# A change to a kernel

A Trainium2 kernel in raw Bass. Each change is traced through the code before it is run; then its result is given, and at the end why.

## The inputs

From the reference program:

~~~python
kernel_name = 'mk_hybrid_d1_jaxref_r8_1d917c'
~~~

The reference program's inputs, by name, type and shape:

~~~text
L0_attn_a_hidden_states: float32 [8, 512, 128]
L0_attn_a_Wq: float32 [128, 128]
L0_attn_a_Wk: float32 [128, 128]
L0_attn_a_Wv: float32 [128, 128]
L0_attn_a_Wb: float32 [128, 4]
L0_attn_a_conv_q_w: float32 [128, 4]
L0_attn_a_conv_k_w: float32 [128, 4]
L0_attn_a_conv_v_w: float32 [128, 4]
L0_attn_a_fir_short_w: float32 [4, 32, 3]
L0_attn_a_fir_long_w: float32 [4, 32, 63]
L0_attn_a_mlp_w1: float32 [160, 256]
L0_attn_a_mlp_b1: float32 [256]
L0_attn_a_mlp_w2: float32 [256, 16]
L0_attn_a_mlp_b2: float32 [16]
L0_attn_a_gate_log_temp: float32 [4]
L0_attn_a_o_norm_w: float32 [32]
L0_attn_a_Wo: float32 [128, 128]
L0_attn_b_wqkv: float32 [3072, 128]
L0_attn_b_wo: float32 [128, 1024]
L0_attn_b_q_norm_w: float32 [64]
L0_attn_b_k_norm_w: float32 [64]
L0_ffn_CB: float32 [128, 128]
L0_ffn_SCB: float32 [128]
L0_ffn_bias: float32 [128]
~~~

## The kernel

This version passes the check below. Parts that the changes do not touch are left out, as marked.

~~~python
from contextlib import ExitStack
import numpy as np
import concourse.bass as bass
from concourse import mybir
F32 = mybir.dt.float32
F16 = mybir.dt.float16
BF16 = mybir.dt.bfloat16
ALU = mybir.AluOpType
ACT = mybir.ActivationFunctionType
AX = mybir.AxisListType
P = 128
B, L, H = 8, 512, 128
TILES = B * L // P
NH, DK = 4, 32
CH = 32
# ... lines 16 to 22 left out
FS, FL = 3, 63
# ... lines 24 to 26 left out
        self.sem, self.per = sem, per
    def at(self, it, k=None):
        return it * self.per + (self.per if k is None else k)
class Chain:
    def __init__(self, sem, per):
        self.sem, self.per, self.k = sem, per, 0
# ... lines 33 to 35 left out
def delta_phase(nc, d, keep):
    with ExitStack() as ctx:
        def sb(name, shape, dt=F32):
            return ctx.enter_context(nc.sbuf_tensor(name, shape, dt))
# ... lines 40 to 47 left out
        pre = [sb(f"pre_{n}", [H, PAIR, CONV - 1 + L]) for n in "qkv"]
        con = [sb(f"con_{n}", [H, PAIR, L]) for n in "qkv"]
        vpad = sb("vpad", [H, PAIR, FS - 1 + L])
        fir = sb("fir", [H, PAIR, L])
# ... lines 52 to 57 left out
        X = sb("X", [P, CH, CH])
# ... lines 59 to 76 left out
        wqkv, wb, cw, fsw, ident, blk, causal = (keep[n] for n in ("wqkv", "wb", "cw", "fsw", "ident", "blk", "causal"))
# ... lines 78 to 139 left out
        def _(pool):
# ... lines 141 to 146 left out
            def front(it):
                for i in range(2):
                    pool.wait_ge(inv_ready.sem, inv_ready.at(it, i + 1))
                    nc.gpsimd.tensor_tensor(sq[:, i, :].rearrange("p (g c) -> p g c", c=DK), ss[:, i].unsqueeze(2).broadcast_to([P, PT * NH, DK]),
                                            zero[:, 0:1].unsqueeze(2).broadcast_to([P, PT * NH, DK]), ALU.add).then_inc(wide_ready.sem, 1)
# ... lines 152 to 160 left out
        def _(act):
# ... lines 162 to 164 left out
            def front(it):
# ... lines 166 to 168 left out
                def turned():
                    act.wait_ge(xT_ps.sem, xT_ps.at(it))
                    nc.scalar.activation(xT[:], ps47[:, 0:2].rearrange("p a b -> p (a b)"), ACT.Copy).then_inc(xT_ready.sem, 1)
                def projected(i):
                    act.wait_ge(proj_ps.sem, proj_ps.at(it, i + 1))
                    nc.scalar.activation(pre[i][:, :, CONV - 1:], (ps47[:, 2:4], ps47[:, 0:2])[i % 2], ACT.Copy).then_inc(pre_ready.sem, 1)
# ... lines 175 to 177 left out
                def silu(i):
                    act.wait_ge(con_ready.sem, con_ready.at(it, i + 1))
                    dst = vpad[:, :, FS - 1:] if i == 2 else con[i][:]
                    nc.scalar.activation(dst, con[i][:], ACT.Silu).then_inc(silu_ready.sem, 1)
# ... lines 182 to 184 left out
                def root(i):
                    act.wait_ge(ss_ps.sem, ss_ps.at(it, i + 1))
                    nc.scalar.activation(ss[:, i], ps23[:, 1, 64 * i + 64:64 * i + 64 + PT * NH], ACT.Sqrt, bias=keep["eps6"][:, 0:1]).then_inc(norm_ready.sem, 1)
# ... lines 188 to 190 left out
            def main(it, more):
                if more:
                    load(it + 1)
                nxt = front(it + 1) if more else []
                act.wait_ge(normed.sem, normed.at(it, 1))
                nc.scalar.activation(WQ[:, :, 1, :], con[0][:].rearrange("p s (n c) -> p (s n) c", c=CH), ACT.Copy).then_inc(qk_ready.sem, 1)
                act.wait_ge(normed.sem, normed.at(it, 2))
                nc.scalar.activation(kT[:], con[1][:].rearrange("p s n -> p (s n)"), ACT.Copy).then_inc(qk_ready.sem, 1)
                act.wait_ge(tok_ps.sem, tok_ps.at(it, 1))
                nc.scalar.activation(v_tok[:, bass.ds(it * PT, PT), :], ps23[:].rearrange("p a (b c) -> p (a b) c", c=H), ACT.Copy).then_inc(tok_out.sem, 1)
                act.wait_ge(tok_ps.sem, tok_ps.at(it, 3))
                nc.scalar.activation(fs_tok[:, bass.ds(it * PT, PT), :], ps23[:].rearrange("p a (b c) -> p (a b) c", c=H), ACT.Copy).then_inc(tok_out.sem, 1)
                for hf in range(2):
                    act.wait_ge(UW_ps.sem, UW_ps.at(it, hf + 1))
                    for w in range(2):
                        nc.scalar.activation(
                            UW[:, 4 * hf:4 * hf + 4, w, :].rearrange("p t (h c) -> p t h c", h=NH),
                            ps47[:, 2 * hf:2 * hf + 2].rearrange("p a (t h w c) -> p (a t) h w c", h=NH, w=2, c=DK)[:, :, :, w, :],
                            ACT.Copy).then_inc(UW_ready.sem, 1)
                act.wait_ge(UWT_ps.sem, UWT_ps.at(it, 1))
                nc.scalar.activation(uT[:], ps01[:].rearrange("p a b -> p (a b)"), ACT.Copy).then_inc(UWT_ready.sem, 1)
                act.wait_ge(UWT_ps.sem, UWT_ps.at(it, 2))
                nc.scalar.activation(WQ[:, :, 0, :], ps23[:].rearrange("p a (x c) -> p (a x) c", c=CH), ACT.Copy).then_inc(UWT_ready.sem, 1)
                for n in range(STEPS):
                    act.wait_ge(u2_ready.sem, u2_ready.at(it, n + 1))
                    nc.scalar.activation(
                        qsT[:].rearrange("p (s x) -> p s x", s=PAIR)[:, :, n * CH:(n + 1) * CH],
                        ps01[:, n % 2, 0:PAIR * 64].rearrange("p (s x) -> p s x", s=PAIR)[:, :, 32:64], ACT.Copy).then_inc(qs_ready.sem, 1)
                    after(n, nxt)
                act.wait_ge(u2t_ps.sem, u2t_ps.at(it))
                nc.scalar.activation(u2tok.rearrange("p a b -> p (a b)"), ps01[:].rearrange("p a b -> p (a b)"), ACT.Copy).then_inc(u2t_ready.sem, 1)
                act.wait_ge(qst_ps.sem, qst_ps.at(it))
                nc.scalar.activation(qstok.rearrange("p a b -> p (a b)"), ps23[:].rearrange("p a b -> p (a b)"), ACT.Copy).then_inc(qst_ready.sem, 1)
# ... lines 224 to 230 left out
        def _(dve):
# ... lines 232 to 240 left out
            def front(it):
                def moments():
# ... lines 243 to 251 left out
                    nc.vector.tensor_scalar(rstd[:], mv[:, :, 1], EPS_LN, None, ALU.add).then_inc(std_ready.sem, 1)
# ... lines 253 to 258 left out
                def taps(i, js):
                    for j in js:
                        w = cw[:, i, j:j + 1]
                        if j == 0:
                            dve.wait_ge(pre_ready.sem, pre_ready.at(it, i + 1))
                            front_chain(nc.vector.tensor_scalar(con[i][:], pre[i][:, :, j:j + L], w, None, ALU.mult), it)
                        else:
                            ins = nc.vector.scalar_tensor_tensor(con[i][:], pre[i][:, :, j:j + L], w, con[i][:], ALU.mult, ALU.add)
# ... lines 267 to 270 left out
                def short_fir():
                    dve.wait_ge(silu_ready.sem, silu_ready.at(it, 3))
                    for j in range(FS):
                        w = fsw[:, j:j + 1]
                        if j == 0:
                            front_chain(nc.vector.tensor_scalar(fir[:], vpad[:, :, j:j + L], w, None, ALU.mult), it)
                        else:
                            ins = nc.vector.scalar_tensor_tensor(fir[:], vpad[:, :, j:j + L], w, fir[:], ALU.mult, ALU.add)
# ... lines 279 to 294 left out
            def main(it, more):
                nxt = front(it + 1) if more else []
# ... lines 297 to 314 left out
                nc.vector.memset(X[:], 0.0).then_inc(dv.sem, 1)
# ... lines 316 to 319 left out
                chain(nc.vector.memset(X[:].rearrange("p a b -> p (a b)")[:, 0:CH * CH:CH + 1], 1.0), it)
                for j in range(CH - 1):
                    r, c = CH - 1 - j, j + 1
                    t3 = tmp[:, 0:r * c].rearrange("p (r c) -> p r c", c=c)
                    chain(nc.vector.tensor_tensor(t3, A[:, j, j + 1:].unsqueeze(2).broadcast_to([P, r, c]),
                                                  X[:, j:j + 1, 0:c].broadcast_to([P, r, c]), ALU.mult), it)
                    chain(nc.vector.tensor_tensor(X[:, j + 1:, 0:c], X[:, j + 1:, 0:c], t3, ALU.subtract), it)
                for c in range(4):
                    q = slice(CH * c, CH * c + CH)
                    last = nc.vector.transpose(TT[q, :, CH * c:CH * c + CH].rearrange("p b i -> p i b"), X[q, :, :])
# ... lines 330 to 363 left out
                nc.vector.tensor_tensor(d_tok[:, bass.ds(it * PT, PT), :], ps01[:].rearrange("p a (b c) -> p (a b) c", c=H),
                                        qstok, ALU.add).then_inc(o_ready.sem, 1)
# ... lines 366 to 376 left out
        def _(pe):
            pe.wait_ge(cleared.sem, 7)
            def front(it):
                def turn():
                    pe.wait_ge(xn_ready.sem, xn_ready.at(it))
                    for t in range(PT):
                        last = nc.tensor.transpose(ps47[:, t // 4, P * (t % 4):P * (t % 4) + P], xn[:, t, :], ident[:])
                    last.then_inc(xT_ps.sem, 1)
                def project(i):
# ... lines 386 to 389 left out
                    for s in range(PAIR):
                        last = nc.tensor.matmul((ps47[:, 2 + s], ps47[:, s])[i % 2], wqkv[:, i, :], xT[:, s * L:(s + 1) * L], start=True, stop=True)
# ... lines 392 to 405 left out
                def widen(i):
                    pe.wait_ge(wide_ready.sem, wide_ready.at(it, i + 1))
                    pe.wait_ge(pre_ready.sem, pre_ready.at(it, 2 if i == 0 else 3))
                    for t in range(PT):
                        last = nc.tensor.transpose(ps47[:, 2 * i + t // 4, P * (t % 4):P * (t % 4) + P], sq[:, i, t * P:(t + 1) * P], ident[:])
# ... lines 411 to 413 left out
            def main(it, more):
                nxt = front(it + 1) if more else []
                pe.wait_ge(silu_ready.sem, silu_ready.at(it, 3))
                pe.wait_ge(norm_ready.sem, norm_ready.at(it, 2))
                for t in range(PT):
                    last = nc.tensor.transpose(ps23[:, t // 4, P * (t % 4):P * (t % 4) + P], vpad[:, t // 4, FS - 1 + P * (t % 4):FS - 1 + P * (t % 4) + P], ident[:])
                last.then_inc(tok_ps.sem, 1)
                pe.wait_ge(qk_ready.sem, qk_ready.at(it, 2))
                for t in range(PT):
                    last = nc.tensor.transpose(ps01[:, t // 4, P * (t % 4):P * (t % 4) + P], kT[:, t * P:(t + 1) * P], ident[:])
# ... lines 424 to 436 left out
                for t in range(PT):
                    last = nc.tensor.transpose(ps23[:, t // 4, P * (t % 4):P * (t % 4) + P], fir[:, t // 4, P * (t % 4):P * (t % 4) + P], ident[:])
# ... lines 439 to 450 left out
                for w, ps in enumerate((ps01, ps23)):
                    for t in range(PT):
                        last = nc.tensor.transpose(ps[:, t // 4, P * (t % 4):P * (t % 4) + P], UW[:, t, w, :], ident[:])
# ... lines 454 to 457 left out
                nc.tensor.matmul(ps23[:, 0, 0:PAIR * DK], ident[:], zero[:], start=True, stop=False, skip_group_check=True)
# ... lines 459 to 474 left out
                for t in range(PT):
                    last = nc.tensor.transpose(ps01[:, t // 4, P * (t % 4):P * (t % 4) + P], u2T[:, t * P:(t + 1) * P], ident[:])
                last.then_inc(u2t_ps.sem, 1)
                pe.wait_ge(S_ready.sem, S_ready.at(it))
                for t in range(PT):
                    last = nc.tensor.transpose(ps23[:, t // 4, P * (t % 4):P * (t % 4) + P], qsT[:, t * P:(t + 1) * P], ident[:])
                last.then_inc(qst_ps.sem, 1)
                if more:
# ... lines 483 to 505 left out
HA, DH = 16, 64
T4 = L // P
MH = 256
EPS_RMS = 1e-6
UNITS = HA * T4
def fir_phase(nc, d, keep, loads):
# ... lines 512 to 514 left out
    with ExitStack() as ctx:
# ... lines 516 to 520 left out
        ps = [ctx.enter_context(nc.psum_tensor(f"fir_ps{i}", [P, TILES, G], F32)) for i in range(2)]
# ... lines 522 to 543 left out
        def _(pe):
            for n in range(2 * B):
# ... lines 546 to 564 left out
        def _(dve):
            for b in range(B):
# ... lines 567 to 577 left out
        def _(act):
            for n in loads:
                act.dma_start(keep[n][:], d[n]).then_inc(weights_in.sem, 16)
            for b in range(B):
                act.wait_ge(turned.sem, 2 * b + 2)
                act.wait_ge(copied.sem, 2 * b + 1)
                last = nc.scalar.activation(windows[1][:, T4 * b:T4 * b + T4, :], turn_ps[:, (2 * b + 1) % 4], ACT.Copy)
                if b < B - 1:
# ... lines 586 to 588 left out
            with act.Fori(0, GROUPS // 2) as it:
                for i in range(2):
                    act.wait_ge(fir_ps.sem, it * 2 + i + 1)
                    nc.scalar.activation(fl_tok[:, :, bass.ds((it * 2 + i) * G, G)], ps[i][:], ACT.Copy).then_inc(fir_free.sem, 1)
# ... lines 593 to 595 left out
class Normer:
    def __init__(self, nc, ctx, name, norms, steps, ident, still, eps, z=None):
        def sb(part, shape):
            return ctx.enter_context(nc.sbuf_tensor(f"{name}_{part}", shape, F32))
        def signal(part, per):
            return Signal(ctx.enter_context(nc.semaphore(f"{name}_{part}")), per)
        self.nc, self.ident, self.still, self.eps = nc, ident, still, eps
# ... lines 603 to 638 left out
    def scalar(self, act, it, n):
        for s in range(GROUP):
            act.wait_ge(self.aggregated.sem, self.aggregated.at(it, GROUP * n + s + 1))
            self.nc.scalar.activation(self.std[:, s], self.mv[:, s, :, 1], ACT.Sqrt, bias=self.eps[:, 0:1]).then_inc(self.std_ready.sem, 1)
    def scalar_out(self, act, it, n, s, dst, bank):
        act.wait_ge(self.zT_ps.sem, self.zT_ps.at(it, GROUP * n + s + 1))
        self.nc.scalar.activation(dst, bank[:], ACT.Copy).then_inc(self.zT_ready.sem, 1)
    def tensor(self, pe, it, n, s, bank):
        pe.wait_ge(self.z_ready.sem, self.z_ready.at(it, GROUP * n + s + 1))
        for t in range(T4):
            last = self.nc.tensor.transpose(bank[:, t * P:(t + 1) * P], self.z[:, s, t, :], self.ident[:])
# ... lines 650 to 652 left out
def gate_phase(nc, d, keep):
    with ExitStack() as ctx:
        def sb(name, shape, dt=F32):
            return ctx.enter_context(nc.sbuf_tensor(name, shape, dt))
        def signal(name, per):
            return Signal(ctx.enter_context(nc.semaphore(name)), per)
        K = keep
        ident, v_tok, d_tok, fs_tok, fl_tok, x_all = (K[n] for n in ("ident", "v_tok", "d_tok", "fs_tok", "fl_tok", "x_all"))
        x_new, zT_all = v_tok, d_tok
        TH = T4 * NH
        zT = sb("zT", [H, GROUP, L])
        cen = sb("cen", [P, GROUP, 4, T4 * H])
        br = sb("br", [P, GROUP, T4, 2, 4 * NH])
        sT = sb("sT", [32, GROUP, L])
        hT = sb("hT", [P, GROUP, 2, L])
# ... lines 668 to 673 left out
        ps = [[ctx.enter_context(nc.psum_tensor(f"gps{s}{i}", [P, 512], F32)) for i in range(2)] for s in range(GROUP)]
        N = Normer(nc, ctx, "gn", 3, 15 * GROUP, ident, K["still"], K["eps5"], z=hT[:, :, 0].rearrange("p s (t c) -> p s t c", t=T4))
# ... lines 676 to 727 left out
        def _(pool):
            with pool.Fori(0, B // GROUP) as it:
# ... lines 730 to 732 left out
                for s in range(GROUP):
# ... lines 734 to 738 left out
                    nc.gpsimd.tensor_tensor(cen[:, s, 0], cen[:, s, 0], cen[:, s, 1], ALU.add).then_inc(firs_mixed.sem, 1)
                for s in range(GROUP):
                    pool.wait_ge(x_mixed.sem, x_mixed.at(it, s + 1))
                    nc.gpsimd.tensor_tensor(xb[:, s], tiles(x_all, it, s), K["bias"][:].unsqueeze(1).broadcast_to([P, T4, H]), ALU.add).then_inc(xb_ready.sem, 1)
                round_over(pool, it)
        @block.scalar
        def _(act):
            with act.Fori(0, B // GROUP) as it:
# ... lines 747 to 760 left out
                for s in range(GROUP):
                    act.wait_ge(sT_ps.sem, sT_ps.at(it, s + 1))
                    nc.scalar.activation(sT[:, s], ps[s][1][0:32, :], ACT.Copy).then_inc(sT_ready.sem, 1)
                for s in range(GROUP):
                    for m in range(2):
                        act.wait_ge(h_ps.sem, h_ps.at(it, 2 * s + m + 1))
                        nc.scalar.activation(hT[:, s, m, :], ps[s][m][:], ACT.Gelu, bias=K["b1"][:, m:m + 1]).then_inc(h_ready.sem, 1)
                for s in range(GROUP):
                    act.wait_ge(lg_ready.sem, lg_ready.at(it, s + 1))
                    nc.scalar.activation(lg[:, s], lg[:, s], ACT.Exp).then_inc(e_ready.sem, 1)
# ... lines 771 to 773 left out
                for s in range(GROUP):
                    act.wait_ge(mvar_ready.sem, mvar_ready.at(it, s + 1))
                    nc.scalar.activation(rr[:, s], rr[:, s], ACT.Sqrt, bias=K["eps5"][:, 0:1], scale=1.0 / DK).then_inc(mstd.sem, 1)
                for s in range(GROUP):
                    act.wait_ge(oT_ps.sem, oT_ps.at(it, s + 1))
                    nc.scalar.activation(oT[:, s], ps[s][1][:], ACT.Copy).then_inc(oT_ready.sem, 1)
# ... lines 780 to 787 left out
        def _(dve):
            with dve.Fori(0, B // GROUP) as it:
# ... lines 790 to 793 left out
                for s in range(GROUP):
                    for j in range(4):
                        last = nc.vector.tensor_reduce(stat(s, 0, j), by_head4(SRCS[j], it, s), AX.X, ALU.add)
# ... lines 797 to 805 left out
                for s in range(GROUP):
                    for j in range(4):
                        dve.wait_ge(sqr_ready.sem, sqr_ready.at(it, 4 * s + j + 1))
                        last = nc.vector.tensor_reduce(stat(s, 1, j), heads4(cen[:, s, j]), AX.X, ALU.add)
# ... lines 810 to 819 left out
                for s in range(GROUP):
                    N.need(dve, it, done[s])
                    done[s] = N.step(nc.vector.tensor_reduce(lgm[:, s], lg[:, s], AX.X, ALU.max))
# ... lines 823 to 825 left out
                for s in range(GROUP):
                    dve.wait_ge(e_ready.sem, e_ready.at(it, s + 1))
                    done[s] = N.step(nc.vector.tensor_reduce(lgm[:, s], lg[:, s], AX.X, ALU.add))
# ... lines 829 to 834 left out
                for s in range(GROUP):
                    dve.wait_ge(w_ready.sem, w_ready.at(it, s + 1))
                    for j, dst in ((2, mix[:, s]), (3, cen[:, s, 2])):
                        last = nc.vector.tensor_tensor(heads(dst), by_head(SRCS[j], it, s), lg[:, s, :, j:j + 1].broadcast_to([P, TH, DK]), ALU.mult)
                    done[s] = N.step(last)
                for s in range(GROUP):
                    N.need(dve, it, done[s])
                    done[s] = N.step(nc.vector.tensor_tensor(mix[:, s], mix[:, s], cen[:, s, 2], ALU.add))
                for s in range(GROUP):
                    N.need(dve, it, done[s])
                    dve.wait_ge(firs_mixed.sem, firs_mixed.at(it, s + 1))
                    nc.vector.tensor_tensor(mix[:, s], mix[:, s], cen[:, s, 0], ALU.add).then_inc(mix_ready.sem, 1)
                for s in range(GROUP):
                    dve.wait_ge(msq_ready.sem, msq_ready.at(it, s + 1))
                    nc.vector.tensor_reduce(rr[:, s], heads(cen[:, s, 3]), AX.X, ALU.add).then_inc(mvar_ready.sem, 1)
# ... lines 850 to 855 left out
                for s in range(GROUP):
                    dve.wait_ge(wo_ps.sem, wo_ps.at(it, s + 1))
                    nc.vector.tensor_tensor(xs(s), xs(s), ps[s][0][:].rearrange("p (t c) -> p t c", t=T4), ALU.add).then_inc(x_mixed.sem, 1)
                dve.wait_ge(x_mixed.sem, x_mixed.at(it))
                N.vector(dve, it, 1, xs)
                for s in range(GROUP):
                    dve.wait_ge(ff_ps.sem, ff_ps.at(it, s + 1))
                    dve.wait_ge(xb_ready.sem, xb_ready.at(it, s + 1))
                    nc.vector.tensor_tensor(tiles(x_new, it, s), xb[:, s], ps[s][0][:].rearrange("p (t c) -> p t c", t=T4), ALU.add).then_inc(ff_done.sem, 1)
# ... lines 865 to 869 left out
        def _(pe):
            with pe.Fori(0, B // GROUP) as it:
# ... lines 872 to 874 left out
                for s in range(GROUP):
                    pe.wait_ge(br_ready.sem, br_ready.at(it, s + 1))
                    for t in range(T4):
                        last = nc.tensor.transpose(ps[s][1][0:32, t * P:(t + 1) * P], br[:, s, t].rearrange("p m x -> p (m x)"), ident[:])
# ... lines 879 to 884 left out
                for s in range(GROUP):
                    pe.wait_ge(h_ready.sem, h_ready.at(it, 2 * s + 2))
                    for t in range(T4):
                        dst = ps[s][0][:, 16 * t:16 * t + 16]
                        nc.tensor.matmul(dst, K["ones"][0:1, :], K["b2"][0:1, :], start=True, stop=False)
                        for m in range(2):
                            last = nc.tensor.matmul(dst, hT[:, s, m, t * P:(t + 1) * P], K["w2"][:, m, :], start=False, stop=m == 1)
                    last.then_inc(lg_ps.sem, 1)
                for s in range(GROUP):
                    pe.wait_ge(on_ready.sem, on_ready.at(it, s + 1))
                    for t in range(T4):
                        last = nc.tensor.transpose(ps[s][1][:, t * P:(t + 1) * P], mix[:, s, t * P:(t + 1) * P], ident[:])
# ... lines 897 to 912 left out
def last_phase(nc, d, keep):
    with ExitStack() as ctx:
        def sb(name, shape, dt=F32):
            return ctx.enter_context(nc.sbuf_tensor(name, shape, dt))
# ... lines 917 to 919 left out
        zT = sb("lzT", [H, GROUP, L])
        xb = sb("lxb", [P, GROUP, T4, H])
        ps = [[ctx.enter_context(nc.psum_tensor(f"lps{s}{i}", [P, 512], F32)) for i in range(2)] for s in range(GROUP)]
        N = Normer(nc, ctx, "ln", 1, 2 * GROUP, K["ident"], K["still"], K["eps5"])
# ... lines 924 to 935 left out
        def _(pool):
            with pool.Fori(0, B // GROUP) as it:
                for s in range(GROUP):
                    nc.gpsimd.tensor_tensor(xb[:, s], tiles(x_all, it, s), K["bias"][:].unsqueeze(1).broadcast_to([P, T4, H]), ALU.add).then_inc(xb_ready.sem, 1)
                round_over(pool, it)
        @block.scalar
        def _(act):
            with act.Fori(0, B // GROUP) as it:
# ... lines 944 to 949 left out
            act.wait_ge(stored.sem, 16 * (B // GROUP))
        @block.vector
        def _(dve):
            with dve.Fori(0, B // GROUP) as it:
                N.vector(dve, it, 0, lambda s: tiles(x_all, it, s))
                for s in range(GROUP):
                    dve.wait_ge(ff_ps.sem, ff_ps.at(it, s + 1))
                    dve.wait_ge(xb_ready.sem, xb_ready.at(it, s + 1))
                    nc.vector.tensor_tensor(tiles(x_all, it, s), xb[:, s], ps[s][1][:].rearrange("p (t c) -> p t c", t=T4), ALU.add).then_inc(ff_done.sem, 1)
# ... lines 959 to 961 left out
        def _(pe):
            with pe.Fori(0, B // GROUP) as it:
# ... lines 964 to 971 left out
def attention_phase(nc, keep):
    with ExitStack() as ctx:
        def sb(name, shape, dt=F32):
            return ctx.enter_context(nc.sbuf_tensor(name, shape, dt))
        def signal(name, per):
            return Signal(ctx.enter_context(nc.semaphore(name)), per)
        K = keep
        ident, x_all, zT_all = K["ident"], K["v_tok"], K["d_tok"]
        HH = HA // 2
        W = HH * DH
        zT = sb("azT", [H, L])
        V = K["fs_tok"][:].rearrange("p (g t a) c -> p g t (a c)", g=2, t=T4)
        ra = K["fl_tok"][:].rearrange("p (n a) c -> p n (a c)", n=2 * T4)
        rb = sb("rb", [P, 2, W])
        sqb = sb("sqb", [P, 2, W])
        ss = sb("ss", [P, 2 * T4, HH])
        kTh = sb("kTh", [P, 2, HH // 2, L], F16)
        kTl = sb("kTl", [P, 2, HH // 2, L], F16)
        qTh = sb("qTh", [P, 2, HH, L], F16)
# ... lines 991 to 998 stand in the diff
        S_BANK, PT_BANK, O_BANK, Q_BANK = ps[0:3], ps[3:5], ps[5:7], ps[7]
        OT_BANK = O_BANK[1]
        z0 = ctx.enter_context(nc.semaphore("z0"))
        z_in = signal("az_in", 1)
        proj = signal("proj", 12)
        sq_done = signal("sq_done", 8)
        v_done = signal("v_done", 4)
        ss_done = signal("ss_done", 8)
        rms_done = signal("rms_done", 1)
        inv_done = signal("inv_done", 1)
        rot_done = signal("rot_done", 8)
        add_done = signal("add_done", 8)
        rope_done = signal("rope_done", 8)
        tr_ps = signal("tr_ps", 8)
        hi_done = signal("hi_done", 8)
        lo_done = signal("lo_done", 8)
        s_ps = signal("s_ps", UNITS)
        max_done = signal("max_done", UNITS)
        p_done = signal("p_done", UNITS)
        pt_ps = signal("pt_ps", UNITS)
        pt_done = [signal("pt_done_dve", UNITS - HA), signal("pt_done_act", HA)]
        o_ps = signal("mo_ps", UNITS)
        rs_done = signal("rs_done", HA)
        o_done = signal("mo_done", HA)
        ot_ps = signal("ot_ps", HA // 2)
        ot_done = signal("ot_done", HA // 2)
        y_ps = signal("y_ps", HA // 2)
        x_done = signal("x_done", HA // 2)
        block = ctx.enter_context(nc.Block())
# ... lines 1028 to 1034 stand in the diff
        LAST_SUM = len(KQ) - 1
        def units_held(e):
            kind, n = EVENTS[e]
            return 1 if kind == "v" or kind == "t" and KQ[n][1] == "k" else 2
        AT_UNIT = [sum(units_held(b) for b in range(e)) for e in range(len(EVENTS))]
        assert AT_UNIT[-1] < HALF
        def beside(u):
            return [e for e in range(len(EVENTS)) if AT_UNIT[e] == u % HALF]
        @block.gpsimd
        def _(pool):
            nc.gpsimd.memset(qTh[:], 0.0).then_inc(z0, 1)
            nc.gpsimd.memset(qTl[:], 0.0).then_inc(z0, 1)
            def rope(st):
                for n in range(len(KQ)):
                    pool.wait_ge(rot_done.sem, rot_done.at(st, n + 1))
                    nc.gpsimd.tensor_tensor(ra[:, n], ra[:, n], rb[:, n % 2], ALU.add).then_inc(add_done.sem, 1)
                pool.wait_ge(add_done.sem, add_done.at(st))
                pool.wait_ge(inv_done.sem, inv_done.at(st))
                for n in range(len(KQ)):
                    a3 = ra[:, n].rearrange("p (h c) -> p h c", c=DH)
                    nc.gpsimd.tensor_tensor(a3, a3, ss[:, n].unsqueeze(2).broadcast_to([P, HH, DH]), ALU.mult).then_inc(rope_done.sem, 1)
            rope(0)
            with pool.Fori(0, B - 1) as it:
                rope(it * 2 + 1)
                rope(it * 2 + 2)
            rope(2 * B - 1)
        @block.scalar
        def _(act):
            act.wait_ge(z0, 2)
            def load_z(n):
                nc.scalar.activation(zT[:], zT_all[:, bass.ds(n * T4, T4), :].rearrange("p t c -> p (t c)"), ACT.Copy).then_inc(z_in.sem, 1)
            def event(st, g, e):
                kind, n = EVENTS[e]
                if kind == "p":
                    act.wait_ge(proj.sem, proj.at(st, e + 1))
                    if n >= 2:
                        act.wait_ge(ss_done.sem, ss_done.at(st, n - 1))
                    nc.scalar.activation(sqb[:, n % 2], Q_BANK[:], ACT.Square).then_inc(sq_done.sem, 1)
                elif kind == "v":
                    act.wait_ge(proj.sem, proj.at(st, e + 1))
                    nc.scalar.activation(V[:, g, n], Q_BANK[:], ACT.Copy).then_inc(v_done.sem, 1)
                else:
                    act.wait_ge(tr_ps.sem, tr_ps.at(st, n + 1))
                    src = Q_BANK[:].rearrange("p (a t) -> p a t", t=P)
                    t, m = KQ[n]
                    ts = slice(t * P, t * P + P)
                    if m == "k":
                        nc.scalar.activation(kTh[:, g, :, ts], src, ACT.Copy).then_inc(hi_done.sem, 1)
                    else:
                        nc.scalar.activation(qTh[0:DH, g, 0::2, ts], src[0:DH], ACT.Copy)
                        nc.scalar.activation(qTh[DH:P, g, 1::2, ts], src[DH:P], ACT.Copy).then_inc(hi_done.sem, 1)
            def root(st):
                act.wait_ge(ss_done.sem, ss_done.at(st))
                nc.scalar.activation(ss[:], ss[:], ACT.Sqrt, bias=K["eps6"][:, 0:1], scale=1.0 / DH).then_inc(rms_done.sem, 1)
            def ot(it, g):
                act.wait_ge(ot_ps.sem, ot_ps.at(it, g + 1))
                if g >= 2:
                    act.wait_ge(y_ps.sem, y_ps.at(it, g - 1))
                nc.scalar.activation(OT[:, g % 2, :], OT_BANK[:], ACT.Copy).then_inc(ot_done.sem, 1)
            def widest_out(it, h):
# ... lines 1095 to 1109 stand in the diff
                            event(st, g, e)
                        if u % HALF == AT_UNIT[LAST_SUM] + 2:
# ... lines 1112 to 1136 stand in the diff
            def event(st, g, e):
                kind, n = EVENTS[e]
                if kind == "v":
                    return
                t, m = KQ[n]
                if kind == "p":
                    tab = K["rope"][:, 0 if m == "k" else 1, t]
                    b4 = Q_BANK[:].rearrange("p (h w c) -> p h w c", w=2, c=DH // 2)
                    r4 = rb[:, n % 2].rearrange("p (h w c) -> p h w c", w=2, c=DH // 2)
                    dve.wait_ge(sq_done.sem, sq_done.at(st, n + 1))
                    nc.vector.tensor_tensor(ra[:, n].rearrange("p (h c) -> p h c", c=DH), Q_BANK[:].rearrange("p (h c) -> p h c", c=DH),
                                            tab[:, 0:1].broadcast_to([P, HH, DH]), ALU.mult)
                    if n >= 2:
                        dve.wait_ge(add_done.sem, add_done.at(st, n - 1))
                    nc.vector.tensor_tensor(r4[:, :, 0], b4[:, :, 1], tab[:, 1:2, 0:32].broadcast_to([P, HH, 32]), ALU.mult)
                    nc.vector.tensor_tensor(r4[:, :, 1], b4[:, :, 0], tab[:, 1:2, 32:64].broadcast_to([P, HH, 32]), ALU.mult).then_inc(rot_done.sem, 1)
                else:
                    dve.wait_ge(hi_done.sem, hi_done.at(st, n + 1))
                    src = Q_BANK[:].rearrange("p (a t) -> p a t", t=P)
                    ts = slice(t * P, t * P + P)
                    if m == "k":
                        nc.vector.tensor_tensor(kTl[:, g, :, ts], src, kTh[:, g, :, ts], ALU.subtract).then_inc(lo_done.sem, 1)
                    else:
                        nc.vector.tensor_tensor(qTl[0:DH, g, 0::2, ts], src[0:DH], qTh[0:DH, g, 0::2, ts], ALU.subtract)
                        nc.vector.tensor_tensor(qTl[DH:P, g, 1::2, ts], src[DH:P], qTh[DH:P, g, 1::2, ts], ALU.subtract).then_inc(lo_done.sem, 1)
            def sums(st, e):
                kind, n = EVENTS[e]
                if kind == "p":
                    nc.vector.tensor_reduce(ss[:, n], sqb[:, n % 2].rearrange("p (h c) -> p h c", c=DH), AX.X, ALU.add).then_inc(ss_done.sem, 1)
            def inverse_rms(st):
                dve.wait_ge(rms_done.sem, rms_done.at(st))
                nc.vector.reciprocal(ss[:], ss[:]).then_inc(inv_done.sem, 1)
            def pt_out(it, u):
                w = P * (UN[u][1] + 1)
# ... lines 1171 to 1177 stand in the diff
            def o_out(it, h):
                dve.wait_ge(rs_done.sem, rs_done.at(it, h + 1))
                dve.wait_ge(o_ps.sem, o_ps.at(it, T4 * h + T4))
                if h >= 4:
                    dve.wait_ge(ot_ps.sem, ot_ps.at(it, h // 2 - 1))
                nc.vector.tensor_tensor(O[:, h // 2 % 2, :, DH * (h % 2):DH * (h % 2) + DH], O_BANK[h % 2][:, 0:T4 * DH].rearrange("p (t c) -> p t c", t=T4),
                                        rs[:, h % 2].unsqueeze(2).broadcast_to([P, T4, DH]), ALU.mult).then_inc(o_done.sem, 1)
            def add(it, g):
                dve.wait_ge(y_ps.sem, y_ps.at(it, g + 1))
                if g:
# ... lines 1188 to 1210 stand in the diff
                            for e in beside(u - 1):
# ... lines 1212 to 1229 stand in the diff
            order = {"q": 0, "k": 1, "v": 2}
            def event(st, g, e):
                kind, n = EVENTS[e]
                if e:
                    before, b = EVENTS[e - 1]
                    if before == "p":
                        pe.wait_ge(rot_done.sem, rot_done.at(st, b + 1))
                    elif before == "v":
                        pe.wait_ge(v_done.sem, v_done.at(st, b + 1))
                    else:
                        pe.wait_ge(lo_done.sem, lo_done.at(st, b + 1))
                if kind == "t":
                    pe.wait_ge(rope_done.sem, rope_done.at(st, n + 1))
                    for a in range(HH // 2):
                        last = nc.tensor.transpose(Q_BANK[:, a * P:(a + 1) * P], ra[:, n, a * P:(a + 1) * P], ident[:])
                    last.then_inc(tr_ps.sem, 1)
                else:
                    t, m = KQ[n] if kind == "p" else (n, "v")
                    c0 = order[m] * HA * DH + g * W
# ... lines 1249 to 1260 stand in the diff
                nc.tensor.matmul(dst[:, 0:w], qTh[:, g, hh, ts], kTl[:, g, hh // 2, 0:w], start=False, stop=True).then_inc(s_ps.sem, 1)
            def turn_p(it, u):
                pe.wait_ge(p_done.sem, p_done.at(it, u + 1))
                if u >= 2:
# ... lines 1265 to 1271 stand in the diff
                sem, value = transposed(it, u)
                pe.wait_ge(sem, value)
                if i == 0 and h >= 2:
                    pe.wait_ge(o_done.sem, o_done.at(it, h - 1))
                if i == 0 and h % 2 and h >= 3:
# ... lines 1277 to 1283 stand in the diff
                pe.wait_ge(o_done.sem, o_done.at(it, 2 * g + 2))
                for t in range(T4):
                    last = nc.tensor.transpose(OT_BANK[:, t * P:(t + 1) * P], O[:, g % 2, t, :], ident[:])
                last.then_inc(ot_ps.sem, 1)
            def out_product(it, g):
                pe.wait_ge(ot_done.sem, ot_done.at(it, g + 1))
# ... lines 1290 to 1310 stand in the diff
                        if i == 0:
# ... lines 1312 to 1330 stand in the diff
            return ctx.enter_context(nc.sbuf_tensor(name, shape, dt))
        def load_all(names, sem):
            with nc.Block() as block:
                @block.sync
                def _(sp):
                    for n in names:
                        sp.dma_start(keep[n][:], d[n]).then_inc(sem, 16)
                    sp.wait_ge(sem, 16 * len(names))
        def loaded(names_shapes, stack):
            for n, shape in names_shapes.items():
                keep[n] = stack.enter_context(nc.sbuf_tensor(n, shape, F32))
            return list(names_shapes)
        keep = {}
        loaded(dict(ident=[P, P], anti=[P, 2 * P], eps6=[P, 1], eps5=[P, 1], still=[P, GROUP + 1]), ctx)
        loaded(dict(v_tok=[P, TILES, H], d_tok=[P, TILES, H], fs_tok=[P, TILES, H]), ctx)
        with ExitStack() as own:
            names = loaded(dict(wqkv=[H, 3, H], wb=[H, NH], cw=[H, 3, CONV], fsw=[H, FS], blk=[P, P], causal=[P, P]), own)
            load_all(["ident", "anti", "eps6", "eps5"] + names, own.enter_context(nc.semaphore("first_in")))
            delta_phase(nc, d, keep)
        names = loaded(dict(fl_tok=[P, TILES, H], bias=[P, H], cbT=[H, H], wqkvT=[H, 3 * HA * DH], woT=[P, HA // 2, H], rope=[P, 2, T4, 2, DH]), ctx)[1:]
        for n in ("identb", "maskb"):
            keep[n] = ctx.enter_context(nc.sbuf_tensor(n, [P, P], BF16))
        with ExitStack() as own:
            names += loaded(dict(x_all=[P, TILES, H], b1=[P, 2], b2=[1, 16], w1x=[H, MH], w1s=[32, MH], w2=[P, 2, 16], ones=[1, P], wo_a=[H, H],
                                 scb=[P, H], onorm=[H, 1], rtemp=[P, 16], mask=[P, P], nw=[P, 2, 2, DH]), own)
# ... lines 1356 to 1360 left out
def tables(nc, K, ctx):
# ... lines 1362 to 1365 left out
    with nc.Block() as block:
        @block.scalar
        def _(act):
            act.wait_ge(step, 2)
            nc.scalar.activation(t[:, 1], t[:, 0], ACT.Exp, scale=-1.0).then_inc(expd, 1)
# ... lines 1371 to 1373 left out
        def _(dve):
# ... lines 1375 to 1382 left out
            chain(nc.vector.tensor_scalar(t[:, 1], t[:, 1], 1.0, None, ALU.add))
            dve.wait_ge(expd, 2)
            chain(nc.vector.scalar_tensor_tensor(g[:], g[:], 0.0, t[:, 2], ALU.max, ALU.add))
            chain(nc.vector.tensor_scalar(g[:], g[:], 1e-4, None, ALU.add))
# ... lines 1387 to 1390 left out
            for w in range(2):
                chain(nc.vector.tensor_tensor(K["rope"][:, w], K["rope"][:, w], K["nw"][:, w].unsqueeze(1).broadcast_to([P, T4, 2, DH]), ALU.mult))
            q_table = K["rope"][:, 1].rearrange("p t w c -> p (t w c)")
            chain(nc.vector.tensor_scalar(q_table, q_table, DH ** -0.5, None, ALU.mult))
            chain(nc.vector.tensor_copy(K["identb"][:], K["ident"][:]))
            chain(nc.vector.tensor_copy(K["maskb"][:], K["mask"][:]))
def layouts(a):
# ... lines 1398 to 1402 left out
    angles = np.arange(L, dtype=f)[:, None] * (f(1.0) / f(10000.0) ** (np.arange(0, DH, 2, dtype=f) / f(DH)))
    cos, sin = np.cos(angles).astype(f), np.sin(angles).astype(f)
    turn = np.stack([np.concatenate([cos, cos], 1), np.concatenate([-sin, sin], 1)], 1)
    turn = turn.reshape(T4, P, 2, DH).transpose(1, 0, 2, 3)
# ... lines 1407 to 1411 left out
    return dict(
        x=a[q + "hidden_states"].reshape(B * L, H),
        wqkv=np.stack([a[q + "Wq"], a[q + "Wk"], a[q + "Wv"]], 1), wb=a[q + "Wb"],
        cw=np.stack([a[q + f"conv_{n}_w"] for n in "qkv"], 1), fsw=a[q + "fir_short_w"].reshape(H, FS),
        ident=np.eye(P, dtype=f), anti=(k[:, None] + np.arange(2 * P)[None, :] == P + P // 2 - 1).astype(f), blk=same.astype(f), causal=(same & (k[:, None] <= k[None, :])).astype(f),
# ... lines 1417 to 1420 left out
        ones=np.ones((1, P), f), wo_a=a[q + "Wo"], cbT=a["L0_ffn_CB"].T.copy(), scb=wide(a["L0_ffn_SCB"], H), bias=wide(a["L0_ffn_bias"], H),
        onorm=np.tile(a[q + "o_norm_w"], NH)[:, None].copy(), rtemp=wide(np.repeat(a[q + "gate_log_temp"], 4), 16),
        wqkvT=a[b + "wqkv"].T.copy(), woT=a[b + "wo"].T.reshape(HA // 2, P, H).transpose(1, 0, 2).copy(),
        rope=np.ascontiguousarray(np.broadcast_to(turn[:, None], (P, 2, T4, 2, DH))), nw=wide(nw, 2, 2, DH),
        mask=np.where(k[:, None] >= k[None, :], f(0), f(-1e30)).astype(f),
    )
def kernel(**inputs):
# ... lines 1428 to 1432 left out
    out = nc.dram_tensor("out_x", (B * L, H), F32, kind="ExternalOutput").ap()
# ... lines 1434 to 1437 left out
    return r.results[0]["out_x"].reshape(B, L, H)
~~~

## The check

Each version is built for the chip and then run in the instruction-level simulator with its race detector on. The run must end, and the outputs must be finite and agree with the reference within bounds. A version can fail by a data race, a semaphore race, a deadlock, NaN or inf, wrong values, a read of memory that it has not written, or a refusal by the build. The simulator fills memory that was never written with NaN and refuses most reads of bytes that still belong to an earlier tile.

## Change 1, to the kernel above

~~~diff
--- before.py
+++ after.py
@@ -991,8 +991,8 @@
         qTl = sb("qTl", [P, 2, HH, L], F16)
         nmx = sb("nmx", [P, 4])
         rs = sb("rs", [P, 2, T4])
-        Pm = sb("Pm", [P, 3, L])
-        PT_ = sb("PTs", [P, 3, L])
+        Pm = sb("Pm", [P, 4, L])
+        PT_ = sb("PTs", [P, 4, L])
         O = sb("O", [P, 2, T4, 2 * DH])
         OT = sb("OT", [P, 2, L])
         ps = [ctx.enter_context(nc.psum_tensor(f"aps{i}", [P, 512], F32)) for i in range(8)]
@@ -1028,7 +1028,8 @@
         def transposed(it, u):
             h, i = UN[u]
             return (pt_done[1].sem, pt_done[1].at(it, h + 1)) if i == T4 - 1 else (pt_done[0].sem, pt_done[0].at(it, (T4 - 1) * h + i + 1))
-        UN = [(h, i) for h in range(HA) for i in range(T4)]
+        LATE = 8
+        UN = [(u // T4, u % T4) for u in range(UNITS + LATE)]
         HALF = UNITS // 2
         KQ = [(t, m) for t in range(T4) for m in "kq"]
         EVENTS = [("p", n) for n in range(len(KQ))] + [("v", t) for t in range(T4)] + [("t", n) for n in range(len(KQ))]
@@ -1095,15 +1096,16 @@
                 u = T4 * h + T4 - 1
                 act.wait_ge(pt_ps.sem, pt_ps.at(it, u + 1))
                 act.wait_ge(o_ps.sem, o_ps.at(it, u - 2))
-                nc.scalar.activation(PT_[:, u % 3, :], PT_BANK[u % 2][:], ACT.Copy).then_inc(pt_done[1].sem, 1)
-            def sequence(it, more):
-                for u, (h, i) in enumerate(UN):
+                nc.scalar.activation(PT_[:, u % 4, :], PT_BANK[u % 2][:], ACT.Copy).then_inc(pt_done[1].sem, 1)
+            def units(it, us, more=True):
+                for u in us:
+                    h, i = UN[u]
                     w = P * (i + 1)
                     if u == HALF and more:
                         act.wait_ge(proj.sem, proj.at(it * 2 + 1))
                         load_z(it + 1)
                     if u < HALF or more:
-                        st, g = it * 2 + 1 + u // HALF, 1 - u // HALF
+                        st, g = it * 2 + 1 + u // HALF, 1 - u // HALF % 2
                         for e in beside(u):
                             if EVENTS[e] == ("v", 0) and u >= HALF:
                                 act.wait_ge(o_ps.sem, o_ps.at(it, HALF))
@@ -1112,25 +1114,25 @@
                             root(st)
                     if i == 1 and h:
                         widest_out(it, h - 1)
-                    act.wait_ge(max_done.sem, max_done.at(it, u + 1))
-                    if u >= 3:
-                        act.wait_ge(pt_ps.sem, pt_ps.at(it, u - 2))
-                    if i == 0 and h >= 2:
-                        act.wait_ge(o_done.sem, o_done.at(it, h - 1))
-                    nc.scalar.activation(Pm[:, u % 3, 0:w], S_BANK[u % 3][:, 0:w], ACT.Exp, bias=nmx[:, u % 4:u % 4 + 1],
-                                         accum_out=rs[:, h % 2, i:i + 1]).then_inc(p_done.sem, 1)
+                    if u < UNITS or more:
+                        act.wait_ge(max_done.sem, max_done.at(it, u + 1))
+                        if u >= 3:
+                            act.wait_ge(pt_ps.sem, pt_ps.at(it, u - 2))
+                        if i == 0 and h >= 2:
+                            act.wait_ge(o_done.sem, o_done.at(it, h - 1))
+                        nc.scalar.activation(Pm[:, u % 4, 0:w], S_BANK[u % UNITS % 3][:, 0:w], ACT.Exp, bias=nmx[:, u % 4:u % 4 + 1],
+                                             accum_out=rs[:, h % 2, i:i + 1]).then_inc(p_done.sem, 1)
                     if i == 0 and h % 2 and h >= 3:
                         ot(it, h // 2 - 1)
-                widest_out(it, HA - 1)
-                ot(it, HA // 2 - 1)
             load_z(0)
             for e in range(len(EVENTS)):
                 event(0, 0, e)
                 if e == LAST_SUM + 1:
                     root(0)
+            units(0, range(LATE))
             with act.Fori(0, B - 1) as it:
-                sequence(it, True)
-            sequence(B - 1, False)
+                units(it, range(LATE, UNITS + LATE))
+            units(B - 1, range(LATE, UNITS + LATE), False)
         @block.vector
         def _(dve):
             dve.wait_ge(z0, 2)
@@ -1171,7 +1173,7 @@
                 dve.wait_ge(pt_ps.sem, pt_ps.at(it, u + 1))
                 if u >= 3:
                     dve.wait_ge(o_ps.sem, o_ps.at(it, u - 2))
-                nc.vector.tensor_copy(PT_[:, u % 3, 0:w], PT_BANK[u % 2][:, 0:w]).then_inc(pt_done[0].sem, 1)
+                nc.vector.tensor_copy(PT_[:, u % 4, 0:w], PT_BANK[u % 2][:, 0:w]).then_inc(pt_done[0].sem, 1)
             def inverse_sums(it, h):
                 dve.wait_ge(p_done.sem, p_done.at(it, T4 * h + T4))
                 nc.vector.reciprocal(rs[:, h % 2], rs[:, h % 2]).then_inc(rs_done.sem, 1)
@@ -1188,23 +1190,25 @@
                     dve.wait_ge(x_done.sem, x_done.at(it, g))
                 x = x_all[:, bass.ds(it * T4, T4), :]
                 nc.vector.tensor_tensor(x, x, OT_BANK[:].rearrange("p (t c) -> p t c", t=T4), ALU.add).then_inc(x_done.sem, 1)
-            def sequence(it, more):
-                for u, (h, i) in enumerate(UN):
+            def units(it, us, more=True):
+                for u in us:
+                    h, i = UN[u]
                     w = P * (i + 1)
-                    dve.wait_ge(s_ps.sem, s_ps.at(it, u + 1))
-                    if u >= 4:
-                        dve.wait_ge(p_done.sem, p_done.at(it, u - 3))
-                    nc.vector.tensor_reduce(nmx[:, u % 4:u % 4 + 1], S_BANK[u % 3][:, 0:w], AX.X, ALU.max, negate=True).then_inc(max_done.sem, 1)
-                    if u >= 2 and UN[u - 2][1] < T4 - 1:
+                    if u < UNITS or more:
+                        dve.wait_ge(s_ps.sem, s_ps.at(it, u + 1))
+                        if u >= 4:
+                            dve.wait_ge(p_done.sem, p_done.at(it, u - 3))
+                        nc.vector.tensor_reduce(nmx[:, u % 4:u % 4 + 1], S_BANK[u % UNITS % 3][:, 0:w], AX.X, ALU.max, negate=True).then_inc(max_done.sem, 1)
+                    if u >= 2 and UN[u - 2][1] < T4 - 1 and (u - 2 < UNITS or more):
                         pt_out(it, u - 2)
-                    if i == 2 and h:
+                    if i == 2 and h and (h - 1 < HA or more):
                         inverse_sums(it, h - 1)
-                    if i == 3 and h:
+                    if i == 3 and h and (h - 1 < HA or more):
                         o_out(it, h - 1)
                     if i == 2 and h % 2 and h >= 3:
                         add(it, h // 2 - 1)
                     if u < HALF or more:
-                        st, g = it * 2 + 1 + u // HALF, 1 - u // HALF
+                        st, g = it * 2 + 1 + u // HALF, 1 - u // HALF % 2
                         for e in beside(u):
                             event(st, g, e)
                         if u % HALF:
@@ -1212,18 +1216,15 @@
                                 sums(st, e)
                         if u % HALF == AT_UNIT[LAST_SUM] + 2:
                             inverse_rms(st)
-                pt_out(it, UNITS - 2)
-                inverse_sums(it, HA - 1)
-                o_out(it, HA - 1)
-                add(it, HA // 2 - 1)
             for e in range(len(EVENTS)):
                 event(0, 0, e)
                 sums(0, e)
                 if e == LAST_SUM + 1:
                     inverse_rms(0)
+            units(0, range(LATE))
             with dve.Fori(0, B - 1) as it:
-                sequence(it, True)
-            sequence(B - 1, False)
+                units(it, range(LATE, UNITS + LATE))
+            units(B - 1, range(LATE, UNITS + LATE), False)
         @block.tensor
         def _(pe):
             pe.wait_ge(z0, 2)
@@ -1249,12 +1250,14 @@
                     nc.tensor.matmul(Q_BANK[:], zT[:, t * P:(t + 1) * P], K["wqkvT"][:, c0:c0 + W], start=True, stop=True).then_inc(proj.sem, 1)
             def scores(it, u):
                 h, i = UN[u]
-                g, hh = h // HH, h % HH
+                g, hh = h // HH % 2, h % HH
                 w = P * (i + 1)
                 ts = slice(i * P, i * P + P)
-                if u >= 3:
+                if u == UNITS:
+                    pe.wait_ge(p_done.sem, p_done.at(it, u))
+                elif u >= 3:
                     pe.wait_ge(p_done.sem, p_done.at(it, u - 2))
-                dst = S_BANK[u % 3]
+                dst = S_BANK[u % UNITS % 3]
                 nc.tensor.matmul(dst[:, 0:w], qTh[:, g, hh, ts], kTh[:, g, hh // 2, 0:w], start=True, stop=False)
                 nc.tensor.matmul(dst[:, 0:w], qTl[:, g, hh, ts], kTh[:, g, hh // 2, 0:w], start=False, stop=False)
                 nc.tensor.matmul(dst[:, w - P:w], K["identb"][:], K["maskb"][:], start=False, stop=False, skip_group_check=True)
@@ -1265,7 +1268,7 @@
                     sem, value = transposed(it, u - 2)
                     pe.wait_ge(sem, value)
                 for j in range(UN[u][1] + 1):
-                    last = nc.tensor.transpose(PT_BANK[u % 2][:, j * P:(j + 1) * P], Pm[:, u % 3, j * P:(j + 1) * P], ident[:])
+                    last = nc.tensor.transpose(PT_BANK[u % 2][:, j * P:(j + 1) * P], Pm[:, u % 4, j * P:(j + 1) * P], ident[:])
                 last.then_inc(pt_ps.sem, 1)
             def values(it, u):
                 h, i = UN[u]
@@ -1277,7 +1280,7 @@
                     pe.wait_ge(x_done.sem, x_done.at(it, h // 2))
                 c0 = DH * (h % HH)
                 for j in range(i + 1):
-                    last = nc.tensor.matmul(O_BANK[h % 2][:, DH * i:DH * i + DH], PT_[:, u % 3, j * P:(j + 1) * P], V[:, h // HH, j, c0:c0 + DH],
+                    last = nc.tensor.matmul(O_BANK[h % 2][:, DH * i:DH * i + DH], PT_[:, u % 4, j * P:(j + 1) * P], V[:, h // HH % 2, j, c0:c0 + DH],
                                             start=j == 0, stop=j == i)
                 last.then_inc(o_ps.sem, 1)
             def out_pair(it, g):
@@ -1290,21 +1293,23 @@
                 for t in range(T4):
                     last = nc.tensor.matmul(OT_BANK[:, t * P:(t + 1) * P], OT[:, g % 2, t * P:(t + 1) * P], K["woT"][:, g, :], start=True, stop=True)
                 last.then_inc(y_ps.sem, 1)
-            def sequence(it, more):
-                for u in range(UNITS):
-                    if u % HALF == 0:
+            def units(it, us, more=True):
+                for u in us:
+                    live = u < UNITS or more
+                    if u % HALF == 0 and live:
                         pe.wait_ge(lo_done.sem, lo_done.at(it * 2 + u // HALF))
                         pe.wait_ge(v_done.sem, v_done.at(it * 2 + u // HALF))
-                    scores(it, u)
-                    if u >= 2:
+                    if live:
+                        scores(it, u)
+                    if u >= 2 and (u - 2 < UNITS or more):
                         turn_p(it, u - 2)
                     if u < HALF or more:
-                        st, g = it * 2 + 1 + u // HALF, 1 - u // HALF
+                        st, g = it * 2 + 1 + u // HALF, 1 - u // HALF % 2
                         for e in beside(u):
-                            if e == 0 and u >= HALF:
+                            if e == 0 and HALF <= u < UNITS:
                                 pe.wait_ge(z_in.sem, z_in.at(it + 1))
                             event(st, g, e)
-                    if u >= 3:
+                    if u >= 3 and (u - 3 < UNITS or more):
                         values(it, u - 3)
                     h, i = UN[u]
                     if h % 2 and h >= 3:
@@ -1312,19 +1317,13 @@
                             out_pair(it, h // 2 - 1)
                         if i == 1:
                             out_product(it, h // 2 - 1)
-                turn_p(it, UNITS - 2)
-                values(it, UNITS - 3)
-                turn_p(it, UNITS - 1)
-                values(it, UNITS - 2)
-                values(it, UNITS - 1)
-                out_pair(it, HA // 2 - 1)
-                out_product(it, HA // 2 - 1)
             pe.wait_ge(z_in.sem, 1)
             for e in range(len(EVENTS)):
                 event(0, 0, e)
+            units(0, range(LATE))
             with pe.Fori(0, B - 1) as it:
-                sequence(it, True)
-            sequence(B - 1, False)
+                units(it, range(LATE, UNITS + LATE))
+            units(B - 1, range(LATE, UNITS + LATE), False)
 def build_kernel(nc, d, out):
     with ExitStack() as ctx:
         def sb(name, shape, dt=F32):
~~~

### Trace

**Step 1. The diff, hunk by hunk.**
- Pm and PT_ grow from 3 to 4 slots of L floats.
- UN is extended to UNITS + LATE = 64 + 8 = 72 entries. `transposed` now sees h up to 17.
- ACT: `widest_out` writes slot u % 4. `sequence` becomes `units`. The stage g becomes `1 - u // HALF % 2`. Exp gets a guard, Pm slot u % 4 and S_BANK[u % 64 % 3]. The tail calls `widest_out(it, HA - 1)` and `ot(it, HA // 2 - 1)` are removed. The loop is rotated: a prologue of units 0..7, loop bodies 8..71, and a last body 8..71 with more=False.
- DVE: PT_ slot is u % 4; max, pt_out, inverse_sums and o_out are guarded; the tail is removed; same rotation.
- PE: `scores` gets g modulo 2, the S_BANK index, and a special wait at u == 64. Pm and PT_ slots are u % 4. V index is modulo 2. The pre-wait, scores, turn_p and values are guarded; the tail is removed; same rotation.
- Touched semaphores include s_ps, max_done, p_done, pt_ps, pt_done, o_ps, o_done, ot_ps, y_ps, x_done, proj, lo_done, v_done, z_in.

**Step 2. Space.** Growth is 2 × 2048 = 4096 bytes per partition. The attention buffers come to about 84 KB. The kept ones (four 16384-byte token buffers, wqkvT 12288, woT, rope and small ones) come to about 89 KB. That is far below the roughly 208 KiB usable.

**Step 3. Slot continuity over the seam.** Unit 64 + k in body `it` is unit k of body it + 1. 64 % 4 = 0, so the slots of nmx, Pm and PT_ continue. `at(it, 64 + k)` = 64·it + 64 + k = `at(it + 1, k)`. pt_done has 48 and 16 per iteration, so h = 16, i = 0 gives 48 + 1, which also continues. Body `it` ends with turn_p(69), values(68) and pt_out(69). The next begins at u = 8 with turn_p(6), values(5) and pt_out(6). Since 69 maps to 5 and 68 to 4, nothing is skipped or doubled.

**Step 4. Do the score banks collide at the seam?** Unit 63 uses 63 % 3 = 0 and unit 64 uses bank 0 too. `if u == UNITS: pe.wait_ge(p_done.sem, p_done.at(it, u))` waits for 64 exps, so exp(63) is finished, and it came after max(63). Unit 65 takes bank 1, last used by 61; it waits for 63 exps. Unit 66 takes bank 2, last used by 62; it waits for 64. Unit 67 takes bank 0 and waits for 65, which covers unit 64.

**Step 5. Can the stronger wait at 64 close a cycle?** exp(63) needs max(63) and pt_ps 61. turn_p(60) is issued at PE unit 62 and scores(63) at PE unit 63, both before scores(64). On DVE, max(63) is first in unit 63. The lo_done wait at u = 64 needs the last "t" event. Event positions are 0,2,..,14 for "p", 16..19 for "v", and 20,21,23,24,26,27,29,30 for "t", so that event sits beside unit 62. No cycle forms there.

**Step 6. Output banks and O.** values(64) waits for o_done 15, so o_out(14) has emptied O_BANK[0]. out_pair(7) runs at PE unit 68, after values(63) at 66, and waits for o_done 16 from DVE unit 67. values(68), at PE unit 71, waits for `x_done.at(it, 8)`, given by add(7) at DVE unit 70. rs slot 0 is rewritten by exp(64) only after o_done 15. These orders hold.

**Step 7. Stages and inputs.** At u = 64, st = 2·it + 3 and g = 1, which equals the first half of body it + 1. The pre-wait is lo_done and v_done at stage 2·it + 2, as it should be. z_in is awaited only for HALF <= u < UNITS, and zT still holds z(it + 1) during stage 2·it + 3. V[:, 1] is rewritten at position 16, after the PE has passed values(63).

**Step 8. The last body, more=False, on PE.** B = 8, so it = 7. For u = 64 and 65, turn_p(62) and turn_p(63) run. From u = 66, `if u >= 2 and (u - 2 < UNITS or more)` is false. Scores stop at 63 and values at 63. pt_ps therefore ends at 8 · 64 = 512. out_pair(7) and out_product(7) run at 68 and 69.

**Step 9. The last body on DVE.** pt_out stops at 62. inverse_sums(15) runs at u = 66 and o_out(15) at 67. At u = 70, `h - 1 < HA` is 16 < 16, false, so inverse_sums(16) is skipped; o_out(16) is skipped at 71. add(7) runs at 70. Every wait there can be met.

**Step 10. The last body on ACT.** Exp is guarded by `if u < UNITS or more`. The line before it is a context line:
`if i == 1 and h:` / `widest_out(it, h - 1)`.
It carries no guard. Who satisfies its calls? At u = 65, UN is (16, 1) and the call is widest_out(7, 15): u = 63, pt_ps 7·64 + 64 = 512, which turn_p(63) provides. At u = 68, `ot(7, 7)` waits for ot_ps 64, provided by out_pair(7). At u = 69, UN is (17, 1) and the call is widest_out(7, 16). Inside, u = 4·16 + 3 = 67, and `act.wait_ge(pt_ps.sem, pt_ps.at(it, u + 1))` needs 7·64 + 68 = 516.

**Step 11. Can 516 be reached?** Only `last.then_inc(pt_ps.sem, 1)` in turn_p raises pt_ps. The calls are units 0..5 in the prologue, 6..69 in each of seven loop bodies, and 6..63 in the last: 6 + 7·64 + 58 = 512. No later turn_p exists. The following wait, o_ps 7·64 + 65 = 513, could not be met either, since values gives 512. The old `sequence` ended at h = 15, so its widest call was h - 1 = 14 plus the tail call for 15. The new range adds h = 17, which only this ACT line leaves open. In the seven loop bodies the same call is legitimate, since turn_p(67) runs at PE unit 69.

**Step 12. Weighing.** The seam's slots, banks and counts appear ordered, and no race is found before the end. The ACT queue meets an unreachable wait at unit 69 of the last body, on every schedule. ScalarE is strict FIFO in the Trainium skill's PSUM page, so nothing behind that wait gets past it and the attention block cannot end. The forecast is a hang.

Verdict before the run: it deadlocks (chance of passing: 2 in 100).

### Result

The version deadlocked.

~~~text
DeadlockException: Deadlock detected!
simulate(): machine quiescent with 5 timeline(s) still parked — deadlock:
  The program has branches, so an instruction said to be still to come may never run.
  Core 0: ACT is stuck at I-5456 (EventSemaphore, just before kernel.py:1099): pt_ps (Sem210) is 512 and must be >= 516. Everything found on this core that adds to it has run; PE I-9398 (Matmult, kernel.py:1271) is the last in program order.
  Core 0: PE is stuck at I-9425 (EventSemaphore, just after kernel.py:1294): barrier_Pool_Activation_PE_DVE_SP_release (Sem97) is 0 and must be >= 1. PL I-9432 (EventSemaphore) would add 4, but comes 1 instruction after I-9431, where PL is stuck; 1 more instruction would add to it.
  Core 0: PL is stuck at I-9431 (EventSemaphore, just after kernel.py:1056): barrier_Pool_Activation_PE_DVE_SP_gather (Sem96) is 3 and must be >= 4. ACT I-9422 (Drain, just after kernel.py:1099) would add 1, but comes 3 instructions after I-5456, where ACT is stuck; 4 more instructions would add to it.
  Core 0: DVE is stuck at I-9427 (EventSemaphore, just after kernel.py:1192): barrier_Pool_Activation_PE_DVE_SP_release (Sem97) is 0 and must be >= 1. PL I-9432 (EventSemaphore) would add 4, but comes 1 instruction after I-9431, where PL is stuck; 1 more instruction would add to it.
  Core 0: SP is stuck at I-9429 (EventSemaphore): barrier_Pool_Activation_PE_DVE_SP_release (Sem97) is 0 and must be >= 1. PL I-9432 (EventSemaphore) would add 4, but comes 1 instruction after I-9431, where PL is stuck; 1 more instruction would add to it.
~~~

## Trying a fix

Steps 10 and 11 found this fault: ACT is stuck at kernel.py:1099 with pt_ps (Sem210) at 512 against 516, the unguarded widest_out(7, 16). PE I-9398 is the last increment. The other four engines stand in the closing barrier, behind ACT. The repair guards the call.

~~~diff
--- before.py
+++ after.py
@@ -1113,5 +1113,5 @@
                         if u % HALF == AT_UNIT[LAST_SUM] + 2:
                             root(st)
-                    if i == 1 and h:
+                    if i == 1 and h and (h - 1 < HA or more):
                         widest_out(it, h - 1)
                     if u < UNITS or more:
~~~

In the last body, h = 16 still calls widest_out(7, 15), which needs pt_ps 512, while h = 17 is skipped, so ACT reaches its end. The loop bodies keep the call for h = 17. ot(7, 7) at unit 68 has its out_pair, and DVE and PE already carry matching guards. No space or count changes. The remaining risk is a race at the seam or the loop boundary that the deadlock hid; the recounted slots and waits show none. Chance of passing: 90 in 100.

The patched version passed the check.

The run confirms that the guard in `widest_out`'s caller removes the hang and that no race or wrong value hid behind it in the simulator; the patched version was not run on a chip. The patch cures the fault. It skips only head 16 in the last body, a head that does not exist there, and gives up no overlap and no part of the change. The printed lines show no other place to mend.

## Why change 1 failed

The rule, from the code and the message, is that a wait above a semaphore's final total never ends. Before the change h ended at 15, so `if i == 1 and h:` could not reach head 16, and the widest copy of head 15 was a separate tail call. A chip would hang too, since nothing in the code raises `pt_ps` further (not run).

The trace in hindsight. Steps 10 and 11 decided it, and both hold. The message also supports steps 8 and 9: PE and DVE are parked only at the closing barrier, so their last-body guards and waits held. The pass of the patched version supports steps 3 to 7 on the seam's slots, banks and counts, within the simulator. No deciding step rested on left-out lines.

To carry over. When a loop is rotated so that its last pass runs beyond the real units, list every call on every engine for the extra indices and check that for every wait made there the increments it counts are also made. Compare the largest awaited value with the total number of increments.
